# A change to a kernel

A Trainium2 kernel in raw Bass. Each change is traced through the code before it is run; then its result is given, and at the end why.

## The kernel

This version passes the check below. Parts that the changes do not touch are left out, as marked.

~~~python
import numpy as np
import concourse.bass as bass
from concourse import mybir
from contextlib import ExitStack
f32 = mybir.dt.float32
f16 = mybir.dt.float16
bf16 = mybir.dt.bfloat16
i32 = mybir.dt.int32
u8 = mybir.dt.uint8
u16 = mybir.dt.uint16
ALU = mybir.AluOpType
ACT = mybir.ActivationFunctionType
AX = mybir.AxisListType
P = 128
NB, S, D = 64, 32, 512
TOK = NB * S
DC = D // P
TB = 4
TW = TOK // TB
NT = TW // P
TT = TOK // P
MODES = 64
LA, LC = 16, 32
PAD = P
KROW = PAD + D
GH = 2
HG = S // GH
ADAPT = 16
GB = 4
GX = 4
NGR = (NB + ADAPT * (GB - 1)) // GB
HID = 1376
HCH = [min(P, HID - P * c) for c in range((HID + P - 1) // P)]
NH = len(HCH)
E, R = 8, 16
BOT, RDIM, NSLOT, VB = 64, 48, 128, 32
RANK = 32
BLK = 64
HALF = 1408
SENT = 6
CMULT = LC + LA
ANCH = TOK // 2
# ... lines 43 to 46 left out
BOUNDS = ((NF4[:-1] + NF4[1:]) * np.float32(0.5)).astype(np.float32)
STEPS = (NF4[1:] - NF4[:-1]).astype(np.float32)
STEEP = 2.0 ** 40
ROUND = float(1.5 * 2 ** 23)
# ... lines 51 to 53 left out
TWO_PI = 2 * np.pi
PI_A = float(np.float32(6.28125))
PI_B = float(np.float32(np.round((TWO_PI - 6.28125) * 2 ** 21) / 2 ** 21))
PI_C = float(np.float32(TWO_PI - 6.28125 - PI_B))
C_ID = 0
C_MUL = C_ID + P
C_IOTA = C_MUL + CMULT
C_L = C_IOTA + P
C_PCOL = C_L + DC
C_BND = C_PCOL + 1
C_COLS = C_BND + len(BOUNDS)
def constants():
    c = np.zeros((P, C_COLS), np.float32)
    c[:, C_ID:C_ID + P] = np.eye(P)
    c[:, C_MUL:C_MUL + CMULT] = np.concatenate([np.arange(LC), LC * np.arange(LA)])
    c[:, C_IOTA:C_IOTA + P] = np.arange(P)
    p = np.arange(P)[:, None]
    c[:, C_L:C_L + DC] = np.arange(DC) * P + p
    c[:, C_PCOL] = np.arange(P)
    c[:, C_BND:] = -BOUNDS * np.float32(STEEP)
    diag = (np.arange(NB)[:, None] == (np.arange(TOK) // S)[None, :]).astype(np.float32)
    return c, diag
def build(nc, A, out):
    ctx = ExitStack()
    with ctx:
        def sb(name, shape, dt=f32):
            return ctx.enter_context(nc.sbuf_tensor(name, shape, dt))
        ps = ctx.enter_context(nc.psum_tensor("ps", [P, 8, 512], f32))
        kpad = nc.dram_tensor("kpad", [S, KROW], f32, kind="Internal")
        xkeep = nc.dram_tensor("xkeep", [P, DC, TOK], f32, kind="Internal")
        X = sb("X", [P, DC, TOK])
# ... lines 85 to 87 left out
        Y = yf.rearrange("p (c n) -> p c n", c=DC)
        uf = Up[:, :, :].rearrange("p c n -> p (c n)")
        uc = uf[:, 0:DC * TOK].rearrange("p (c n) -> p c n", c=DC)
        T = sb("T", [P, 2, GH, D])
# ... lines 92 to 96 left out
        def chunk(wf, c):
            return wf[:, c * DC * P:c * DC * P + DC * HCH[c]].rearrange("p (k h) -> p k h", k=DC)
# ... lines 99 to 108 left out
        NTR = LC + 2 * LA
        trig = w1f[:, 0:S * NTR].rearrange("p (h m) -> p h m", h=S)
        dec = w1f[:, S * NTR:S * (NTR + CMULT)].rearrange("p (h m) -> p h m", h=S)
        whole = w2f[:, 0:S * NTR].rearrange("p (h m) -> p h m", h=S)
        n0 = S * NTR
        pc = w2f[:, n0:n0 + S * LA].rearrange("p (h m) -> p h m", h=S)
        pq = w2f[:, n0 + S * LA:n0 + 2 * S * LA].rearrange("p (h m) -> p h m", h=S)
        n0 += 2 * S * LA
        HQ = S // 4
        ksb = w2f[:, n0:n0 + HQ * LC].rearrange("p (h m) -> p h m", h=HQ)
        kdk = w2f[:, n0 + HQ * LC:n0 + 2 * HQ * LC].rearrange("p (h m) -> p h m", h=HQ)
        n0 += 2 * HQ * LC
        sm = w2f[:, n0:n0 + 32 * S].rearrange("p (k h) -> p k h", h=S)
        zpad = w3f[0:S, 5120:5120 + PAD]
        strips = [T[:, i, :, :] for i in range(2)] + [
            w3f[:, 2048 + i * GH * D:2048 + (i + 1) * GH * D].rearrange("p (k l) -> p k l", k=GH) for i in range(3)]
        NS = len(strips)
        w0u = w1f[:, 4992:5504].bitcast(u8).rearrange("p (c o) -> p c o", c=DC)
        w0 = w3f[:, 0:2048].rearrange("p (c o) -> p c o", c=DC)
        h16a = acc[:, 0:1024].bitcast(u16).rearrange("p (c o) -> p c o", c=DC)
        h16b = raw[:, 1, 0:1024].bitcast(u16).rearrange("p (c o) -> p c o", c=DC)
# ... lines 130 to 145 left out
        NWS, WSINC = 3, [16, 32, 16]
        WS = [[w3f[:, o + c * D:o + (c + 1) * D] for c in range(k)] for o, k in ((DC * D, DC), (2 * DC * D, DC - 1), (0, DC))]
        WS[1].append(w1f[:, (NH - 3) * DC * P:(NH - 2) * DC * P])
        NG = 4
# ... lines 150 to 184 left out
        UPS = [(tb, c) for pair in range(0, TB, 2) for c in range(NH) for tb in (pair, pair + 1)]
        DOWNS = [(tb, c) for tb in range(TB) for c in range(NH)]
        in_u = [Up[:, i % DC, i // DC * TW:(i // DC + 1) * TW] for i in range(2 * DC)]
        RING = len(in_y) + len(in_x) + len(in_t) + len(in_u)
        T_FIRST = RING - len(in_t)
        slots, kept_x, after = {}, [], {}
# ... lines 191 to 207 left out
        X_FIRST = min(UPS.index(n) for n in kept_x)
        X_LAST = max(DOWNS.index(n) for n in kept_x)
        free = [0]
        def cut(n, parts=P):
            a = free[0]
            free[0] += n
            assert free[0] <= DC * TOK
            return uf[0:parts, a:a + n]
        def tiles(n, k, parts=P):
            return cut(n * k, parts).rearrange("p (t k) -> p t k", t=n)
# ... lines 218 to 232 left out
        PR = w1f[:, 0:TT * NSLOT].rearrange("p (t k) -> p t k", t=TT)
        PT = w1f[:, 2048:4096]
        SL, ZA, YM = 0, RANK, 2 * RANK
# ... lines 236 to 250 left out
        G = yf[:, TOK:2 * TOK]
# ... lines 252 to 257 left out
        lv = sb("lv", [P, TT])
        lvs = sb("lvs", [P, 2])
        lrn = sb("lrn", [P, TT])
        den = sb("den", [P, TT])
        gq = sb("gq", [P, 6, TT])
        s = {}
        for n in """l_zq g_xs d_nrm m_ready m_used g_nrm d_xs p_w16 a_rk a_v2 p_rke a_kk g_pad d_wz p_va a_va p_lgt a_lgt l_l3 a_w16 d_w16 d_ak d_rmx a_fo g_x2 l_cst l_s4 l_s5 l_w0 l_u l_x l_len l_ids l_kpz l_kp0 l_kp1 l_kp2 l_kp3 l_dsk g_dsk d_kz l_keep l_back l_strip0 l_strip1 l_strip2 l_strip3 l_strip4 l_raw0 l_raw1 l_wa0 l_wa1 l_wa2 l_late l_prep l_l3w
                l_sml l_diag l_bm l_out d_sl
                v_step d_ones d_zp0 d_ang a_ang d_pp p_k d_k d_w0 p_conv d_conv p_ffn0 d_x1
                d_oneh p_ord d_ord p_ad ad_out  d_dq p_qt a_qt p_gu a_silu d_h p_down d_x2
                p_prep a_v1 p_v2 p_lg d_gl a_ge d_gate p_ha a_ha p_gx d_hg p_c2 a_c2 g_xc
                p_tr d_st p_q a_q p_gup a_gu p_lr a_lr p_sc d_am a_pr a_lv p_lv a_sg d_un a_gt
                d_pn p_pt a_pt p_aux d_x3 p_za a_zt d_yd d_ys a_yg d_gex p_gb a_g d_zg p_sl d_mx g_mx d_lg3 a_e3 d_th a_mk
                d_w3 p_wt a_wt p_pm d_zp p_o d_o""".split():
            s[n] = ctx.enter_context(nc.semaphore(n))
        block = ctx.enter_context(nc.Block())
        UNITS = [(1, c) for c in range(NH)] + [(3, q) for q in range(4)]
        NU = len(UNITS)
        LEV = len(BOUNDS)
        PARTS = LEV * NU
        NCV, NF0, NAD = 10, 26, 57
        UP_A = 18
        BANKS0 = [4, 5, 0, 1, 2, 3]
        BANKS_AUX = [6, 7, 4, 5]
        BANKS3 = [2, 3, 6, 7, 4, 5, 0, 1]
        QB = np.cumsum([0] + [2 if k == 1 else (NH + 3) // 4 for k, _ in UNITS]).tolist()
        K_CONV = [min(max(g - 4, 0), NCV) for g in range(HG)]
        K_FFN0 = [NCV + min(2 * (n + 1), NF0) for n in range(TB * DC)]
        AD_LAST = K_FFN0[-1] + NAD
        K_AD = [K_FFN0[-1] + (a + 1) * NAD // ADAPT for a in range(ADAPT)]
        W12 = LEV * NH
        K_UP = [AD_LAST - (-(W12 - AD_LAST) * (n + 1) // UP_A) if n < UP_A else
# ... lines 290 to 292 left out
        def normed(eng, u):
            if u == 0:
                eng.wait_ge(s["g_nrm"], 1)
            else:
                eng.wait_ge(s["d_nrm"], u)
        QBANK = [6 + i % 2 if i < QB[2] else 4 + i % 4 for i in range(QB[NU])]
        def free_bank(i):
            return max([j + 1 for j in range(i) if QBANK[j] == QBANK[i]], default=0)
        def parts_of(K, i, first=0):
            return range(K[i - 1] if i else first, K[i])
        def units_between(a, b):
            return [u for u in range(NU) if a < LEV * (u + 1) <= b]
        def turns_ffn0(n):
            return units_between(K_FFN0[n - 3] if n >= 3 else 0, K_FFN0[n - 2]) if n >= 2 else []
        def turns_ad(a):
            if a == 0:
                return []
            return units_between(K_AD[a - 2] if a >= 2 else K_FFN0[-1], K_AD[a - 1]) + (
                units_between(K_AD[a - 1], K_AD[a]) if a == ADAPT - 1 else [])
        def turns_up(n):
            late = [u for u in units_between(AD_LAST, PARTS)]
            at = {u: min(next(i for i in range(RING) if K_UP[i] >= LEV * (u + 1)) + (1 if u == NU - 2 else 2), RING - 1)
                  for u in late}
            return [u for u in late if at[u] == n]
        def unit_shape(u):
            return (HCH[UNITS[u][1]], 2 * D) if UNITS[u][0] == 1 else (P, HALF)
        def acc_of(u):
            return acc if u % 2 == 0 else tf if u >= 3 else acc_early
        def banks_before(u):
            return QB[u - 1] if u >= 2 else 0
# ... lines 323 to 343 left out
        def down_bank(tb):
            return 4 - 4 * (tb % 2)
        def tok(tb):
            return slice(tb * TW, (tb + 1) * TW)
        def tile(tb, t):
            return slice(tb * TW + t * P, tb * TW + (t + 1) * P)
        @block.sync
        def _(sp):
            halves = [slice(half * MODES, (half + 1) * MODES) for half in range(2)]
            sp.dma_start(sm[:, 0, :], A["log_dt"].partition_broadcast(P)).then_inc(s["l_s4"], 16)
            for r in halves:
                sp.dma_start(sm[r, 1, :], A["log_A_real"]).then_inc(s["l_s4"], 16)
                sp.dma_start(sm[r, 2, :], A["A_imag"]).then_inc(s["l_s4"], 16)
            sp.dma_start(cst[:, :], A["const"]).then_inc(s["l_cst"], 16)
            for r in halves:
                sp.dma_start(sm[r, 3, :], A["C_re"]).then_inc(s["l_s5"], 16)
                sp.dma_start(sm[r, 4, :], A["C_im"]).then_inc(s["l_s5"], 16)
            sp.dma_start(leni[:, 0, :], A["len0"].partition_broadcast(P)).then_inc(s["l_len"], 16)
            sp.dma_start(leni[:, 1, :], A["len3"].partition_broadcast(P)).then_inc(s["l_len"], 16)
            sp.dma_start(w0u, A["w0"].bitcast(u8).rearrange("(c p) o -> p c o", p=P)).then_inc(s["l_w0"], 16)
            sp.dma_start(wsc[:, :], A["w0scale"].partition_broadcast(P)).then_inc(s["l_w0"], 16)
            for c in range(DC):
                sp.dma_start(uc[:, c, :], A["xconv"][c]).then_inc(s["l_u"], 16)
            def load_unit(u):
                kind, c = UNITS[u]
                if u >= 2:
                    sp.wait_ge(s["m_ready"], 15 * (u - 1))
                    sp.wait_ge(s[f"l_raw{u % 2}"], 32 * (u // 2))
                slot = raw[:, u % 2, :]
                got = s[f"l_raw{u % 2}"]
                if kind == 1:
                    h = HCH[c]
                    sp.dma_start(slot[0:h, 0:D], A["w1"][c * P:c * P + h, :]).then_inc(got, 16)
                    sp.dma_start(slot[0:h, D:2 * D], A["w2"][c * P:c * P + h, :]).then_inc(got, 16)
                else:
                    g, q = c // 2, c % 2
                    o = q * (2 * HID - HALF)
                    for k in range(2):
                        cols = slice(k * HALF // 2, (k + 1) * HALF // 2)
                        sp.dma_start(slot[:, cols], A["w3"][g * P:(g + 1) * P, o + cols.start:o + cols.stop]
                                     ).then_inc(got, 16)
            load_unit(0)
            sp.dma_start(X[:, :, :], A["xT"].rearrange("(c p) n -> p c n", p=P)).then_inc(s["l_x"], 16)
            kv = kpad.ap()
            sp.wait_ge(s["d_zp0"], 1)
            sp.dma_start(kv[:, 0:PAD], zpad).then_inc(s["l_kpz"], 16)
            sp.wait_ge(s["g_dsk"], 1)
            for q in range(4):
                sp.dma_start(sm[q * 32:q * 32 + 1, 5, 0:HQ], A["Dskip"][q * HQ:(q + 1) * HQ].rearrange("(a h) -> a h", a=1)
                             ).then_inc(s["l_dsk"], 16)
            kr = kv[:, PAD:KROW].rearrange("h (a c) -> a h c", a=LA)
            sp.wait_ge(s["d_k"], 1)
            for q in range(4):
                sp.dma_start(kr[:, q * HQ:(q + 1) * HQ, :], ksb[q * 32:q * 32 + LA, :, :]).then_inc(s[f"l_kp{q}"], 16)
            sp.wait_ge(s["l_kpz"], 16)
            for g in range(HG):
                if g >= NS:
                    sp.wait_ge(s["p_conv"], g - NS + 1)
                    sp.wait_ge(s[f"l_strip{g % NS}"], 16 * (g // NS))
                if g * GH % HQ == 0:
                    sp.wait_ge(s[f"l_kp{g * GH // HQ}"], 16)
                sp.dma_start(strips[g % NS], bass.AP(kpad, g * GH * KROW + 1, [[1, P], [KROW, GH], [1, D]])
                             ).then_inc(s[f"l_strip{g % NS}"], 16)
                if g == NS - 1:
                    sp.wait_ge(s["d_w0"], 1)
                    load_unit(1)
                for u in units_between(K_CONV[g - NS - 1] if g > NS else 0, K_CONV[g - NS]) if g >= NS else []:
                    load_unit(u + 2)
            def keep(tb):
                sp.wait_ge(s["d_x1"], (tb + 1) * DC)
                sp.dma_start(xkeep.ap()[:, :, tok(tb)], X[:, :, tok(tb)]).then_inc(s["l_keep"], 16)
            def load_adapter(a):
                w = a % NWS
                if w == 1:
                    sp.dma_start(w3f[:, 2 * DC * D:2 * DC * D + (DC - 1) * D].rearrange("p (c o) -> p c o", c=DC - 1),
                                 A["wa"][a][0:(DC - 1) * P, :].rearrange("(c p) o -> p c o", p=P)).then_inc(s["l_wa1"], 16)
                    sp.dma_start(WS[1][DC - 1], A["wa"][a][(DC - 1) * P:, :]).then_inc(s["l_wa1"], 16)
                else:
                    o = DC * D if w == 0 else 0
                    sp.dma_start(w3f[:, o:o + DC * D].rearrange("p (c o) -> p c o", c=DC),
                                 A["wa"][a].rearrange("(c p) o -> p c o", p=P)).then_inc(s[f"l_wa{w}"], 16)
            sp.wait_ge(s["p_conv"], HG)
            load_adapter(0)
            load_adapter(1)
# ... lines 428 to 480 left out
        def _(pool):
            nc.gpsimd.memset(sm[:, 5, :], 0.0).then_inc(s["g_dsk"], 1)
            nc.gpsimd.memset(kdk, 0.0).then_inc(s["g_dsk"], 1)
            pool.dma_start(idc_i[:, :], A["ids"].rearrange("(n a) -> n a", a=1)).then_inc(s["l_ids"], 16)
            pool.dma_start(idr_i[:, :], A["ids"].partition_broadcast(NB)).then_inc(s["l_ids"], 16)
            for dst, src in ((l2r[:, :, :], A["wr"].rearrange("(c p) o -> p c o", p=P)), (rq48[:, :], A["wrq"]),
                             (akT[0:BOT, :], A["akT"]),
                             (akT[BOT:BOT + 1, :], A["log_rel"].partition_broadcast(1)),
                             (kk[BOT:BOT + 1, 0:NSLOT], A["log_rel"].partition_broadcast(1)),
                             (bu1[:, :], A["bu1"].rearrange("(n a) -> n a", a=1)), (wu2[:, :], A["wu2"]),
                             (gsc[:, 0:1], A["gate_w1"].partition_broadcast(P)),
                             (gsc[:, 1:2], A["gate_bias"].partition_broadcast(P)),
                             (gsc[:, 2:3], A["bu2"].partition_broadcast(P)),
                             (b3[:, :], A["b3"]), (b8[:, :], A["b3row"][0:E].partition_broadcast(P)),
                             (lim[:, :], A["lim"]), (limT[:, :], A["limT"]),
                             (cw[hi64, :], A["conv_w"].partition_broadcast(NB)),
                             (lc_i[hi64, :], A["len3"].rearrange("(n a) -> n a", a=1))):
                pool.dma_start(dst, src).then_inc(s["l_sml"], 16)
            for q in range(4):
                src = A["lang"][q]
                pool.dma_start(lan_i[q * S:(q + 1) * S, :], src.partition_broadcast(S)).then_inc(s["l_sml"], 16)
            pool.wait_ge(s["l_dsk"], 64)
            pool.wait_ge(s["g_dsk"], 2)
            nc.gpsimd.tensor_copy(kdk[:, :, 0], sm[:, 5, 0:HQ]).then_inc(s["g_dsk"], 1)
            h, w = unit_shape(0)
            pool.wait_ge(s["d_rmx"], 1)
            r = raw[0:h, 0, 0:w].rearrange("p (n k) -> p n k", k=BLK)
            nc.gpsimd.tensor_tensor(r, r, rmax[0:h, 0:w // BLK].unsqueeze(2).to_broadcast([h, w // BLK, BLK]),
                                    ALU.mult).then_inc(s["g_nrm"], 1)
            pool.wait_ge(s["d_ord"], 1)
            first = [pool.value_load(order[0:1, GX + i:GX + i + 1], min_val=0, max_val=NB - 1) for i in range(12)]
            pool.wait_ge(s["d_x1"], TB * DC)
            pool.sem_inc(s["g_xs"], GX - GB + 1)
            for i, b in enumerate(first):
                pool.tensor_copy(Y[:, :, (GX + i) * S:(GX + i + 1) * S], X[:, :, bass.ds(b * S, S)]).then_inc(s["g_xs"], 1)
            with pool.Fori(GX // 4 + 3, NB // 4) as t:
                bs = [pool.value_load(order[0:1, bass.ds(t * 4 + i, 1)], min_val=0, max_val=NB - 1) for i in range(4)]
                for i, b in enumerate(bs):
                    pool.tensor_copy(Y[:, :, bass.ds(t * (4 * S) + i * S, S)], X[:, :, bass.ds(b * S, S)]).then_inc(s["g_xs"], 1)
            nc.gpsimd.memset(Yp[:, DC * TOK:], 0.0).then_inc(s["g_xs"], GB)
            pool.wait_ge(s["l_back"], 16 * TB)
            for tb in range(TB - 2):
                pool.wait_ge(s["a_fo"], tb + 1)
                with pool.Fori(0, TW // S // 4) as t:
                    bs = [pool.value_load(order[0:1, bass.ds(t * 4 + (tb * (TW // S) + i), 1)], min_val=0, max_val=NB - 1)
                          for i in range(4)]
                    for i, b in enumerate(bs):
                        pool.tensor_tensor(X[:, :, bass.ds(b * S, S)], X[:, :, bass.ds(b * S, S)],
                                           fo[tb][:, :, bass.ds(t * (4 * S) + i * S, S)], ALU.add
                                           ).then_inc(s["g_x2"], 1)
            pool.wait_ge(s["p_down"], TB * NH)
            nc.gpsimd.memset(wz[:, :, 2 * E:ZA], 0.0).then_inc(s["g_pad"], 1)
            nc.gpsimd.memset(w3f[0:YM, 0:TOK], 0.0).then_inc(s["g_pad"], 1)
            for tb in range(TB):
                pool.wait_ge(s["a_c2"], tb + 1)
                pool.wait_ge(s["p_c2"], tb + 1)
                nc.gpsimd.tensor_tensor(X[:, :, tok(tb)], X[:, :, tok(tb)], Y[:, :, tok(tb)], ALU.add
                                        ).then_inc(s["g_xc"], 1)
            pool.wait_ge(s["d_mx"], 1)
            nc.gpsimd.partition_all_reduce(gm2, mx2, P, bass.bass_isa.ReduceOp.absmax).then_inc(s["g_mx"], 1)
        NSML = 16 * 20
        @block.scalar
        def _(act):
            act.wait_ge(s["d_ang"], 1)
            nc.scalar.activation(dec, dec, ACT.Exp).then_inc(s["a_ang"], 1)
            turn1 = float(np.float32(2 * 3.1415925))
            nc.scalar.activation(sm[:, 10, :], sm[:, 13, :], ACT.Sin, scale=-turn1).then_inc(s["a_ang"], 1)
            nc.scalar.activation(sm[:, 11, :], sm[:, 8, :], ACT.Sin, scale=turn1).then_inc(s["a_ang"], 1)
            nc.scalar.activation(sm[:, 12, :], sm[:, 8, :], ACT.Sin, scale=turn1 / 2).then_inc(s["a_ang"], 1)
            act.wait_ge(s["d_ang"], 2)
            nc.scalar.activation(trig, whole, ACT.Sin, scale=-turn1).then_inc(s["a_ang"], 1)
            def level(m):
                u, i = divmod(m, LEV)
                h, w = unit_shape(u)
                normed(act, u)
                if m >= 2:
                    act.wait_ge(s["m_used"], m - 1)
                nc.scalar.activation(above[0:h, m % 2, 0:w], raw[0:h, u % 2, 0:w], ACT.Relu,
                                     scale=STEEP, bias=cst[0:h, C_BND + i:C_BND + i + 1]).then_inc(s["m_ready"], 1)
            def evac_quant(u):
                for m, pairs in enumerate(quant_dests(u)):
                    act.wait_ge(s["p_qt"], QB[u] + m + 1)
                    for dst, src in pairs:
                        last = nc.scalar.activation(dst, src, ACT.Copy)
                    last.then_inc(s["a_qt"], 1)
# ... lines 566 to 590 left out
            def layer1_out(tb):
                act.wait_ge(s["p_down"], (tb + 1) * NH)
                b0 = down_bank(tb)
                nc.scalar.activation(fo[tb], ps[:, b0:b0 + 4, :], ACT.Copy).then_inc(s["a_fo"], 1)
# ... lines 595 to 623 left out
            def logits(tb):
                act.wait_ge(s["p_lgt"], tb + 1)
                if tb:
                    act.wait_ge(s["p_lg"], tb)
                nc.scalar.activation(lgT, ps[:, 1, 0:P], ACT.Copy).then_inc(s["a_lgt"], 1)
            def rank_in(tb):
                act.wait_ge(s["p_ha"], tb + 1)
                if tb:
                    act.wait_ge(s["d_hg"], tb)
                nc.scalar.activation(ha, ps[:, 0, :], ACT.Copy).then_inc(s["a_ha"], 1)
                act.wait_ge(s["d_gl"], tb + 1)
                nc.scalar.activation(ge, ge, ACT.Exp).then_inc(s["a_ge"], 1)
# ... lines 636 to 668 left out
            def turned(tb):
                act.wait_ge(s["p_pt"], tb + 1)
                nc.scalar.activation(PT[:, tok(tb)], ps[:, 4 + tb % 2, :], ACT.Copy).then_inc(s["a_pt"], 1)
            def slices(tb):
                act.wait_ge(s["p_za"], tb + 1)
                nc.scalar.activation(zt[:, tok(tb)], ps[0:YM, tb, :], ACT.Copy).then_inc(s["a_zt"], 1)
# ... lines 675 to 687 left out
            act.wait_ge(s["d_th"], 1)
            nc.scalar.activation(mk3, mk3, ACT.Sigmoid, scale=2.0).then_inc(s["a_mk"], 1)
            for k in range(2):
                act.wait_ge(s["p_wt"], k + 1)
                nc.scalar.activation(wT[:, k * 512:(k + 1) * 512], ps[0:E, k, :], ACT.Copy).then_inc(s["a_wt"], 1)
        @block.tensor
        def _(pe):
            def mm(o, l, r, start, stop, **kw):
                return nc.tensor.matmul(o, l, r, start=start, stop=stop, **kw)
            pe.wait_ge(s["d_pp"], 1)
            pe.wait_ge(s["d_kz"], 1)
            for i in range(HQ):
                for q in range(4):
                    h = q * HQ + i
                    last = mm(ps[q * 32:q * 32 + LA, 6, i * LC:(i + 1) * LC], pc[:, h, :], trig[:, h, 0:LC], True, True)
            last.then_inc(s["p_k"], 1)
            pe.wait_ge(s["l_cst"], 16)
            pe.wait_ge(s["d_ones"], 1)
            pe.wait_ge(s["d_oneh"], 1)
            mm(ps[0:1, 5, 0:NB], cst[0:NB, C_PCOL:C_PCOL + 1], oneh[:, 0:NB], True, True)
            mm(ps[0:1, 5, NB:NB + ADAPT + 1], ones[0:NB, 0:1], oneh[:, NB:], True, True).then_inc(s["p_ord"], 1)
            def turn_unit(u):
                kind, c = UNITS[u]
# ... lines 711 to 722 left out
                        groups.append([(ps[0:HCH[i], QBANK[n + m], (i - c0) * P:(i - c0 + 1) * P],
                                        acc[:, o + i * P:o + i * P + HCH[i]], P) for i in range(c0, min(c0 + 4, NH))])
                for m, group in enumerate(groups):
                    if free_bank(n + m):
                        pe.wait_ge(s["a_qt"], free_bank(n + m))
                    elif n + m < 2:
                        pe.wait_ge(s["d_k"], 1)
                    else:
                        pe.wait_ge(s["d_x1"], TB * DC)
                    for dst, src, h in group:
                        last = nc.tensor.transpose(dst, src, ident[0:h, 0:h])
                    last.then_inc(s["p_qt"], 1)
            pe.wait_ge(s["l_u"], 16 * DC)
            for g in range(HG):
                pe.wait_ge(s[f"l_strip{g % NS}"], 16 * (g // NS + 1))
                if g >= 6:
                    pe.wait_ge(s["d_conv"], g - 5)
# ... lines 740 to 747 left out
                last.then_inc(s["p_conv"], 1)
            pe.wait_ge(s["d_conv"], HG)
            pe.wait_ge(s["d_w0"], 1)
            pe.wait_ge(s["d_ord"], 1)
            bounds = []
# ... lines 753 to 783 left out
            def up(n):
                tb, c = UPS[n]
                h = HCH[c]
                if tb == 0:
                    pe.wait_ge(s["a_qt"], QB[c + 1])
                if n >= 2:
                    pe.wait_ge(s["d_h"], n - 1)
                for wf, bk in ((w1f, n % 2), (w2f, 2 + n % 2)):
                    for k in range(DC):
                        last = mm(ps[0:h, bk, :], chunk(wf, c)[:, k, :], Up[:, k, tok(tb)], k == 0, k == DC - 1)
                last.then_inc(s["p_gu"], 1)
            def down(n):
                tb, c = DOWNS[n]
                h = HCH[c]
                pe.wait_ge(s["d_h"], UPS.index((tb, c)) + 1)
                if c == 0 and tb >= 2:
                    pe.wait_ge(s["a_fo"], tb - 1)
                if c == 0 and tb == 1:
                    pe.wait_ge(s["d_h"], TB * NH)
                for oc in range(DC):
                    last = mm(ps[:, down_bank(tb) + oc, :], W3T[0:h, c, oc * P:(oc + 1) * P], slots[tb, c][0:h, :], c == 0, c == NH - 1)
                last.then_inc(s["p_down"], 1)
# ... lines 806 to 843 left out
            def logits(tb):
                if tb >= 2:
                    pe.wait_ge(s["a_q"], tb - 1)
                for c in range(DC):
                    for t in range(NT):
                        last = mm(ps[32 * t:32 * t + E, 1, 0:P], l2r[:, c, :], X[:, c, tile(tb, t)], c == 0, c == DC - 1)
                last.then_inc(s["p_lgt"], 1)
            def rank_in(tb):
                for c in range(DC):
                    last = mm(ps[:, 0, :], l2a[:, c, :], X[:, c, tok(tb)], c == 0, c == DC - 1)
                last.then_inc(s["p_ha"], 1)
            def turn_logits(tb):
                pe.wait_ge(s["a_lgt"], tb + 1)
                nc.tensor.transpose(ps[:, 2, 0:P], lgT, ident).then_inc(s["p_lg"], 1)
# ... lines 858 to 924 left out
            def slices(tb):
                if tb == 0:
                    pe.wait_ge(s["a_q"], TB)
                if tb == 2:
                    pe.wait_ge(s["d_st"], TT)
                pe.wait_ge(s["g_xc"], tb + 1)
                for c in range(DC):
                    mm(ps[:, tb, :], wz[:, c, :], X[:, c, tok(tb)], c == 0, False)
            def slices_aux(tb):
                pe.wait_ge(s["a_pt"], tb + 1)
                mm(ps[:, tb, :], va, PT[:, tok(tb)], False, True).then_inc(s["p_za"], 1)
            def turn_probs(tb):
                pe.wait_ge(s["d_pn"], tb + 1)
                if tb >= 2:
                    pe.wait_ge(s["a_pt"], tb - 1)
                for t in range(NT):
                    last = nc.tensor.transpose(ps[:, 4 + tb % 2, t * P:(t + 1) * P], PR[:, tb * NT + t, :], ident)
                last.then_inc(s["p_pt"], 1)
# ... lines 943 to 954 left out
            def aux(n):
                tb, oc = n // DC, n % DC
                if n >= 4:
                    pe.wait_ge(s["d_x3"], n - 3)
                mm(ps[:, BANKS_AUX[n % 4], :], v2[:, oc * P:(oc + 1) * P], PT[:, tok(tb)], True, True).then_inc(s["p_aux"], 1)
# ... lines 960 to 976 left out
            def spread_gate(tb):
                pe.wait_ge(s["d_gex"], tb + 1)
                if tb >= 2:
                    pe.wait_ge(s["a_g"], tb - 1)
                else:
                    pe.wait_ge(s["a_zt"], tb + 1)
                    pe.wait_ge(s["d_yd"], tb + 1)
                mm(ps[:, tb % 2, :], ones[:, :], gex[tb], True, True).then_inc(s["p_gb"], 1)
            def ranks(tb):
                if tb == 0:
                    pe.wait_ge(s["a_wt"], 2)
                mm(ps[:, tb // 2, tb % 2 * 256:tb % 2 * 256 + 256], lim4[:, :], wT[:, tb * 256:(tb + 1) * 256], True, True
                   ).then_inc(s["p_pm"], 1)
            def lift(n):
                tb, oc = n // DC, n % DC
                pe.wait_ge(s["d_zp"], tb + 1)
                g = slice(oc * RANK, (oc + 1) * RANK)
                mm(ps[:, BANKS3[n % 8], :], bm4[g, :], zq[g, tok(tb)], False, True).then_inc(s["p_o"], 1)
# ... lines 995 to 1026 left out
        def _(dve):
            V = nc.vector
            count = [0]
            def link(ins):
                count[0] += 1
                ins.then_inc(s["v_step"], 1)
                dve.wait_ge(s["v_step"], count[0])
            def tt(o, a, b, op):
                link(V.tensor_tensor(o, a, b, op))
            def ts(o, a, x, y, op0, op1):
                link(V.tensor_scalar(o, a, x, y, op0, op1))
            def stt(o, a, x, b, op0, op1):
                link(V.scalar_tensor_tensor(out=o, in0=a, scalar=x, in1=b, op0=op0, op1=op1))
            V.memset(ones[:, :], 1.0).then_inc(s["d_ones"], 1)
            V.memset(zpad, 0.0).then_inc(s["d_zp0"], 1)
            V.memset(ps[:, 6, 0:HQ * LC], 0.0).then_inc(s["d_kz"], 1)
            dve.wait_ge(s["l_s4"], 80)
            sl_ = [sm[:, i, :] for i in range(32)]
            ldt, lar, aim, cre, cim = sl_[0:5]
            def expm1(x, y, one, w):
                k, r, p, sc_ = w
                ts(k, x, LOG2E, ROUND, ALU.mult, ALU.add)
                ts(k, k, ROUND, -126.0, ALU.subtract, ALU.max)
                stt(r, k, -LN2_HI, x, ALU.mult, ALU.add)
                stt(r, k, -LN2_LO, r, ALU.mult, ALU.add)
                ts(p, r, 1.0 / 40320, None, ALU.mult, ALU.bypass)
                for c in (1.0 / 5040, 1.0 / 720, 1.0 / 120, 1.0 / 24, 1.0 / 6, 0.5, 1.0):
                    stt(p, p, c, r, ALU.add, ALU.mult)
                ts(sc_.bitcast(i32), k, 127.0, float(2 ** 23), ALU.add, ALU.mult)
                tt(p, p, sc_, ALU.mult)
                if one:
                    ts(sc_, sc_, -1.0, None, ALU.add, ALU.bypass)
                tt(y, p, sc_, ALU.add)
# ... lines 1060 to 1072 left out
            ts(sl_[9], f_, 0.25, None, ALU.add, ALU.bypass)
            ts(n_, sl_[9], ROUND, None, ALU.add, ALU.bypass)
            stt(n_, n_, ROUND, sl_[9], ALU.subtract, ALU.subtract)
            dve.wait_ge(s["l_cst"], 16)
            mul = cst[:, C_MUL:C_MUL + CMULT].unsqueeze(1).to_broadcast([P, S, CMULT])
            V.tensor_tensor(dec, a_.unsqueeze(2).to_broadcast([P, S, CMULT]), mul, ALU.mult).then_inc(s["d_ang"], 1)
            tt(trig[:, :, 0:CMULT], f_.unsqueeze(2).to_broadcast([P, S, CMULT]), mul, ALU.mult)
            ts(trig[:, :, CMULT:], trig[:, :, LC:CMULT], 0.25, None, ALU.add, ALU.bypass)
            ts(trig[0:MODES, :, 0:LC], trig[0:MODES, :, 0:LC], 0.25, None, ALU.add, ALU.bypass)
            ts(whole, trig, ROUND, None, ALU.add, ALU.bypass)
            V.scalar_tensor_tensor(out=whole, in0=whole, scalar=ROUND, in1=trig, op0=ALU.subtract, op1=ALU.subtract
                                   ).then_inc(s["d_ang"], 1)
            expm1(a_, sl_[18], True, [sl_[19], sl_[20], sl_[21], sl_[22]])
            em1 = sl_[18]
            dve.wait_ge(s["a_ang"], 4)
            dve.wait_ge(s["l_s5"], 64)
            cb, sb_, hb = sl_[10], sl_[11], sl_[12]
            t1, t2, zr, zi, dn, rr, ri, yr, yi, cr, ci = sl_[19:30]
# ... lines 1091 to 1100 left out
            def cmul(xr, xi, ar, ai, br, bi):
                tt(t1, ar, br, ALU.mult)
                tt(t2, ai, bi, ALU.mult)
                tt(xr, t1, t2, ALU.subtract)
                tt(t1, ar, bi, ALU.mult)
                tt(t2, ai, br, ALU.mult)
                tt(xi, t1, t2, ALU.add)
            cmul(yr, yi, cre, cim, zr, zi)
            cmul(cr, ci, yr, yi, rr, ri)
            al, be = sl_[30], sl_[31]
            lo, hi = slice(0, MODES), slice(MODES, P)
            ts(al[lo], cr[lo], 2.0, None, ALU.mult, ALU.bypass)
            ts(al[hi], ci[hi], -2.0, None, ALU.mult, ALU.bypass)
            ts(be[lo], ci[lo], -2.0, None, ALU.mult, ALU.bypass)
            ts(be[hi], cr[hi], -2.0, None, ALU.mult, ALU.bypass)
            dve.wait_ge(s["a_ang"], 5)
            tt(trig[:, :, 0:LC], trig[:, :, 0:LC], dec[:, :, 0:LC], ALU.mult)
            tt(pc, trig[:, :, CMULT:], al.unsqueeze(2).to_broadcast([P, S, LA]), ALU.mult)
            tt(pq, trig[:, :, LC:CMULT], be.unsqueeze(2).to_broadcast([P, S, LA]), ALU.mult)
            tt(pc, pc, pq, ALU.add)
            V.tensor_tensor(pc, pc, dec[:, :, LC:], ALU.mult).then_inc(s["d_pp"], 1)
            dve.wait_ge(s["p_k"], 1)
            dve.wait_ge(s["g_dsk"], 3)
            V.tensor_tensor(ksb, ps[:, 6, 0:HQ * LC].rearrange("p (h c) -> p h c", c=LC), kdk, ALU.add).then_inc(s["d_k"], 1)
            dve.wait_ge(s["l_ids"], 32)
            link(V.tensor_copy(idc[:, :], idc_i[:, :]))
            link(V.tensor_copy(keyr[:, :], idr_i[:, :]))
            ts(idc[:, :], idc[:, :], 0.0, float(ADAPT - 1), ALU.max, ALU.min)
            ts(keyr[:, :], keyr[:, :], 0.0, float(ADAPT - 1), ALU.max, ALU.min)
            stt(keyc[:, :], idc[:, :], float(NB), cst[0:NB, C_PCOL:C_PCOL + 1], ALU.mult, ALU.add)
# ... lines 1131 to 1136 left out
            def start_unit(u):
                h, w = unit_shape(u)
                nb = w // BLK
                dve.wait_ge(s[f"l_raw{u % 2}"], 32 * (u // 2 + 1))
                r = raw[0:h, u % 2, 0:w].rearrange("p (n k) -> p n k", k=BLK)
                am_ = amax[0:h, u % 2, 0:nb]
                if u == 1:
                    normed(dve, 0)
                link(V.tensor_reduce(am_, r, AX.X, ALU.max, apply_absolute_value=True))
                link(V.tensor_scalar(rmax[0:h, 0:nb], am_, 0.0, None, ALU.is_equal))
                tt(rmax[0:h, 0:nb], rmax[0:h, 0:nb], am_, ALU.add)
                V.reciprocal(rmax[0:h, 0:nb], rmax[0:h, 0:nb]).then_inc(s["d_rmx"], 1)
                dve.wait_ge(s["d_rmx"], u + 1)
                if u == 0:
                    return
                V.tensor_tensor(r, r, rmax[0:h, 0:nb].unsqueeze(2).to_broadcast([h, nb, BLK]), ALU.mult
                                ).then_inc(s["d_nrm"], 1)
                normed(dve, u)
            def level(m):
                u, i = divmod(m, LEV)
                h, w = unit_shape(u)
                ac = acc_of(u)[0:h, 0:w]
                if m == LEV:
                    for q in range(4):
                        dve.wait_ge(s[f"l_kp{q}"], 16)
                if i == 0 and banks_before(u):
                    dve.wait_ge(s["p_qt"], banks_before(u))
                if i == 5 and u + 1 < NU:
                    start_unit(u + 1)
                dve.wait_ge(s["m_ready"], m + 1)
                src = above[0:h, m % 2, 0:w]
                if i == 0:
                    V.tensor_scalar(ac, src, float(STEPS[0]), float(NF4[0]), ALU.min, ALU.add
                                    ).then_inc(s["m_used"], 1)
                else:
                    V.scalar_tensor_tensor(out=ac, in0=src, scalar=float(STEPS[i]), in1=ac,
                                           op0=ALU.min, op1=ALU.add).then_inc(s["m_used"], 1)
                dve.wait_ge(s["m_used"], m + 1)
                if i == LEV - 1:
                    nb = w // BLK
                    acb = ac.rearrange("p (n k) -> p n k", k=BLK)
                    V.tensor_tensor(acb, acb, amax[0:h, u % 2, 0:nb].unsqueeze(2).to_broadcast([h, nb, BLK]), ALU.mult
                                    ).then_inc(s["d_dq"], 1)
                    dve.wait_ge(s["d_dq"], u + 1)
            def conv_out(g):
                dve.wait_ge(s["p_conv"], g + 1)
                V.tensor_tensor(Y.rearrange("p c (b s) -> p c s b", s=S)[:, :, g * GH:(g + 1) * GH, :],
                                ps[:, g % 6, :].rearrange("p (c k b) -> p c k b", c=DC, k=GH),
                                mnat[:, :, :].unsqueeze(2).to_broadcast([P, DC, GH, NB]), ALU.mult
                                ).then_inc(s["d_conv"], 1)
            start_unit(0)
            dve.wait_ge(s["l_w0"], 32)
            link(V.tensor_copy(h16a, w0u))
            link(V.tensor_scalar(h16b, h16a, 0x7F, 7, ALU.bitwise_and, ALU.logical_shift_left))
            link(V.tensor_scalar(h16a, h16a, 0x80, 8, ALU.bitwise_and, ALU.logical_shift_left))
            link(V.tensor_tensor(h16a, h16a, h16b, ALU.bitwise_or))
            V.tensor_scalar(w0, h16a.bitcast(f16), 256.0, None, ALU.mult).then_inc(s["d_w0"], 1)
            dve.wait_ge(s["p_ord"], 1)
            link(V.tensor_copy(order[:, 0:NB], ps[0:1, 5, 0:NB]))
            n_, m_, w_, e_ = (cnt[:, i, :] for i in range(4))
            link(V.tensor_copy(gord[:, 0:ADAPT + 1], ps[0:1, 5, NB:NB + ADAPT + 1]))
            tt(n_, gord[:, 1:ADAPT + 1], gord[:, 0:ADAPT], ALU.subtract)
            ts(m_, n_, 1.0 / GB, 0.5 - 0.5 / GB, ALU.mult, ALU.add)
# ... lines 1200 to 1214 left out
            stt(gord[:, ADAPT + 1:], giota, float(GB), gord[:, ADAPT + 1:], ALU.mult, ALU.add)
            V.tensor_copy(order[:, NB:], gord[:, :]).then_inc(s["d_ord"], 1)
            dve.wait_ge(s["l_len"], 32)
            link(V.tensor_copy(lenf[:, :, :], leni[:, :, :]))
            for c in range(DC):
                link(V.tensor_scalar(mnat[:, c, :], lenf[:, 0, :], cst[:, C_L + c:C_L + c + 1], None, ALU.is_gt))
            for g in range(HG):
                for k in parts_of(K_CONV, g):
                    level(k)
                conv_out(g)
            dve.wait_ge(s["l_x"], 16)
            for n in range(TB * DC):
                tb, oc = n // DC, n % DC
                if n == (TB - 1) * DC:
                    first = [dve.value_load(order[0:1, i:i + 1], min_val=0, max_val=NB - 1) for i in range(GX)]
                for k in parts_of(K_FFN0, n, K_CONV[-1]):
                    level(k)
# ... lines 1232 to 1235 left out
            for i, b in enumerate(first):
                dve.tensor_copy(Y[:, :, i * S:(i + 1) * S], X[:, :, bass.ds(b * S, S)]).then_inc(s["d_xs"], 1)
            dve.wait_ge(s["d_conv"], HG)
            for c in range(DC):
                link(V.tensor_scalar(mnat[:, c, :], lenf[:, 1, :], cst[:, C_L + c:C_L + c + 1], None, ALU.is_gt))
# ... lines 1241 to 1243 left out
            def hidden(n):
                h = HCH[UPS[n][1]]
                dve.wait_ge(s["a_silu"], n + 1)
                if n >= RING:
                    dve.wait_ge(s["p_down"], after[n] + 1)
                if n == T_FIRST:
                    dve.wait_ge(s["p_qt"], QB[NU - 1])
                if n == X_FIRST:
                    dve.wait_ge(s["l_keep"], 16 * TB)
                    dve.wait_ge(s["g_xs"], NB - GB + 1)
                V.tensor_tensor(slots[UPS[n]][0:h, :], sg[n % 2][0:h, :], ps[0:h, 2 + n % 2, :], ALU.mult
                                ).then_inc(s["d_h"], 1)
# ... lines 1256 to 1291 left out
            V.tensor_scalar(akT[0:BOT, :], akT[0:BOT, :], float(BOT ** -0.5), None, ALU.mult).then_inc(s["d_ak"], 1)
# ... lines 1293 to 1313 left out
            V.tensor_copy(wz[:, :, YM:], mnat[:, :, :]).then_inc(s["d_wz"], 1)
            dve.wait_ge(s["l_l3w"], 16)
            V.tensor_copy(wz[:, :, 0:E], l3w[:, :, 0:E]).then_inc(s["d_wz"], 1)
# ... lines 1317 to 1366 left out
            def add_aux(tb):
                for oc in range(DC):
                    n = tb * DC + oc
                    dve.wait_ge(s["p_aux"], n + 1)
                    V.tensor_tensor(X[:, oc, tok(tb)], X[:, oc, tok(tb)], ps[:, BANKS_AUX[n % 4], :], ALU.add
                                    ).then_inc(s["d_x3"], 1)
# ... lines 1373 to 1437 left out
def kernel(**inputs):
# ... lines 1439 to 1469 left out
    arrays, A = {}, {}
    for name, a in lay.items():
        a = _np.ascontiguousarray(a)
        arrays[f"in_{name}"] = a
        A[name] = nc.dram_tensor(f"in_{name}", a.shape, _mybir.dt.from_np(a.dtype), kind="ExternalInput").ap()
    out = nc.dram_tensor("out_T", (D, TOK), f32, kind="ExternalOutput").ap()
# ... lines 1476 to 1479 left out
~~~

## The check

Each version is built for the chip and then run in the instruction-level simulator with its race detector on. The run must end, and the outputs must be finite and agree with the reference within bounds. A version can fail by a data race, a semaphore race, a deadlock, NaN or inf, wrong values, a read of memory that it has not written, or a refusal by the build. The simulator fills memory that was never written with NaN and refuses most reads of bytes that still belong to an earlier tile.

## Change 1, to the kernel above

~~~diff
--- before.py
+++ after.py
@@ -114,7 +114,7 @@
         pc = w2f[:, n0:n0 + S * LA].rearrange("p (h m) -> p h m", h=S)
         pq = w2f[:, n0 + S * LA:n0 + 2 * S * LA].rearrange("p (h m) -> p h m", h=S)
         n0 += 2 * S * LA
-        HQ = S // 4
+        HQ, HF, HE = S // 4, S // 2, S // 8
         ksb = w2f[:, n0:n0 + HQ * LC].rearrange("p (h m) -> p h m", h=HQ)
         kdk = w2f[:, n0 + HQ * LC:n0 + 2 * HQ * LC].rearrange("p (h m) -> p h m", h=HQ)
         n0 += 2 * HQ * LC
@@ -261,7 +261,7 @@
         den = sb("den", [P, TT])
         gq = sb("gq", [P, 6, TT])
         s = {}
-        for n in """l_zq g_xs d_nrm m_ready m_used g_nrm d_xs p_w16 a_rk a_v2 p_rke a_kk g_pad d_wz p_va a_va p_lgt a_lgt l_l3 a_w16 d_w16 d_ak d_rmx a_fo g_x2 l_cst l_s4 l_s5 l_w0 l_u l_x l_len l_ids l_kpz l_kp0 l_kp1 l_kp2 l_kp3 l_dsk g_dsk d_kz l_keep l_back l_strip0 l_strip1 l_strip2 l_strip3 l_strip4 l_raw0 l_raw1 l_wa0 l_wa1 l_wa2 l_late l_prep l_l3w
+        for n in """l_zq g_xs d_nrm m_ready m_used g_nrm d_xs p_w16 a_rk a_v2 p_rke a_kk g_pad d_wz p_va a_va p_lgt a_lgt l_l3 a_w16 d_w16 d_ak d_rmx a_fo g_x2 l_cst l_s4 l_s5 l_w0 l_u l_x l_len l_ids l_kpz l_kp0 l_kp1 l_kp2 l_kp3 l_kq0 l_kq1 l_kq2 l_kq3 l_dsk g_dsk d_kz l_keep l_back l_strip0 l_strip1 l_strip2 l_strip3 l_strip4 l_raw0 l_raw1 l_wa0 l_wa1 l_wa2 l_late l_prep l_l3w
                 l_sml l_diag l_bm l_out d_sl
                 v_step d_ones d_zp0 d_ang a_ang d_pp p_k d_k d_w0 p_conv d_conv p_ffn0 d_x1
                 d_oneh p_ord d_ord p_ad ad_out  d_dq p_qt a_qt p_gu a_silu d_h p_down d_x2
@@ -389,22 +389,27 @@
             sp.dma_start(kv[:, 0:PAD], zpad).then_inc(s["l_kpz"], 16)
             sp.wait_ge(s["g_dsk"], 1)
             for q in range(4):
-                sp.dma_start(sm[q * 32:q * 32 + 1, 5, 0:HQ], A["Dskip"][q * HQ:(q + 1) * HQ].rearrange("(a h) -> a h", a=1)
-                             ).then_inc(s["l_dsk"], 16)
+                sp.dma_start(sm[q * 32:q * 32 + 1, 5, 0:HQ].rearrange("p (f i) -> p f i", f=2),
+                             A["Dskip"].rearrange("(a f q i) -> a q f i", a=1, f=2, q=4)[:, q]).then_inc(s["l_dsk"], 16)
             kr = kv[:, PAD:KROW].rearrange("h (a c) -> a h c", a=LA)
-            sp.wait_ge(s["d_k"], 1)
-            for q in range(4):
-                sp.dma_start(kr[:, q * HQ:(q + 1) * HQ, :], ksb[q * 32:q * 32 + LA, :, :]).then_inc(s[f"l_kp{q}"], 16)
+            def store_k(f):
+                sp.wait_ge(s["d_k"], f + 1)
+                for q in range(4):
+                    h = f * HF + q * HE
+                    sp.dma_start(kr[:, h:h + HE, :], ksb[q * 32:q * 32 + LA, f * HE:(f + 1) * HE, :]).then_inc(s[f"l_k{'pq'[f]}{q}"], 16)
+            store_k(0)
             sp.wait_ge(s["l_kpz"], 16)
             for g in range(HG):
                 if g >= NS:
                     sp.wait_ge(s["p_conv"], g - NS + 1)
                     sp.wait_ge(s[f"l_strip{g % NS}"], 16 * (g // NS))
-                if g * GH % HQ == 0:
-                    sp.wait_ge(s[f"l_kp{g * GH // HQ}"], 16)
+                if g * GH % HE == 0:
+                    sp.wait_ge(s[f"l_k{'pq'[g * GH // HF]}{g * GH // HE % 4}"], 16)
                 sp.dma_start(strips[g % NS], bass.AP(kpad, g * GH * KROW + 1, [[1, P], [KROW, GH], [1, D]])
                              ).then_inc(s[f"l_strip{g % NS}"], 16)
-                if g == NS - 1:
+                if g == NS - 2:
+                    store_k(1)
+                if g == HG // 2:
                     sp.wait_ge(s["d_w0"], 1)
                     load_unit(1)
                 for u in units_between(K_CONV[g - NS - 1] if g > NS else 0, K_CONV[g - NS]) if g >= NS else []:
@@ -547,8 +552,10 @@
             nc.scalar.activation(sm[:, 10, :], sm[:, 13, :], ACT.Sin, scale=-turn1).then_inc(s["a_ang"], 1)
             nc.scalar.activation(sm[:, 11, :], sm[:, 8, :], ACT.Sin, scale=turn1).then_inc(s["a_ang"], 1)
             nc.scalar.activation(sm[:, 12, :], sm[:, 8, :], ACT.Sin, scale=turn1 / 2).then_inc(s["a_ang"], 1)
-            act.wait_ge(s["d_ang"], 2)
-            nc.scalar.activation(trig, whole, ACT.Sin, scale=-turn1).then_inc(s["a_ang"], 1)
+            for f in range(2):
+                hs = slice(f * HF, (f + 1) * HF)
+                act.wait_ge(s["d_ang"], f + 2)
+                nc.scalar.activation(trig[:, hs, :], whole[:, hs, :], ACT.Sin, scale=-turn1).then_inc(s["a_ang"], 1)
             def level(m):
                 u, i = divmod(m, LEV)
                 h, w = unit_shape(u)
@@ -694,13 +701,14 @@
         def _(pe):
             def mm(o, l, r, start, stop, **kw):
                 return nc.tensor.matmul(o, l, r, start=start, stop=stop, **kw)
-            pe.wait_ge(s["d_pp"], 1)
-            pe.wait_ge(s["d_kz"], 1)
-            for i in range(HQ):
-                for q in range(4):
-                    h = q * HQ + i
-                    last = mm(ps[q * 32:q * 32 + LA, 6, i * LC:(i + 1) * LC], pc[:, h, :], trig[:, h, 0:LC], True, True)
-            last.then_inc(s["p_k"], 1)
+            pe.wait_ge(s["d_kz"], 2)
+            for f in range(2):
+                pe.wait_ge(s["d_pp"], f + 1)
+                for i in range(HE):
+                    for q in range(4):
+                        h = f * HF + q * HE + i
+                        last = mm(ps[q * 32:q * 32 + LA, 6 + f, i * LC:(i + 1) * LC], pc[:, h, :], trig[:, h, 0:LC], True, True)
+                last.then_inc(s["p_k"], 1)
             pe.wait_ge(s["l_cst"], 16)
             pe.wait_ge(s["d_ones"], 1)
             pe.wait_ge(s["d_oneh"], 1)
@@ -726,7 +734,7 @@
                     if free_bank(n + m):
                         pe.wait_ge(s["a_qt"], free_bank(n + m))
                     elif n + m < 2:
-                        pe.wait_ge(s["d_k"], 1)
+                        pe.wait_ge(s["d_k"], 2)
                     else:
                         pe.wait_ge(s["d_x1"], TB * DC)
                     for dst, src, h in group:
@@ -1039,7 +1047,8 @@
                 link(V.scalar_tensor_tensor(out=o, in0=a, scalar=x, in1=b, op0=op0, op1=op1))
             V.memset(ones[:, :], 1.0).then_inc(s["d_ones"], 1)
             V.memset(zpad, 0.0).then_inc(s["d_zp0"], 1)
-            V.memset(ps[:, 6, 0:HQ * LC], 0.0).then_inc(s["d_kz"], 1)
+            for f in range(2):
+                V.memset(ps[:, 6 + f, 0:HE * LC], 0.0).then_inc(s["d_kz"], 1)
             dve.wait_ge(s["l_s4"], 80)
             sl_ = [sm[:, i, :] for i in range(32)]
             ldt, lar, aim, cre, cim = sl_[0:5]
@@ -1076,12 +1085,15 @@
             dve.wait_ge(s["l_cst"], 16)
             mul = cst[:, C_MUL:C_MUL + CMULT].unsqueeze(1).to_broadcast([P, S, CMULT])
             V.tensor_tensor(dec, a_.unsqueeze(2).to_broadcast([P, S, CMULT]), mul, ALU.mult).then_inc(s["d_ang"], 1)
-            tt(trig[:, :, 0:CMULT], f_.unsqueeze(2).to_broadcast([P, S, CMULT]), mul, ALU.mult)
-            ts(trig[:, :, CMULT:], trig[:, :, LC:CMULT], 0.25, None, ALU.add, ALU.bypass)
-            ts(trig[0:MODES, :, 0:LC], trig[0:MODES, :, 0:LC], 0.25, None, ALU.add, ALU.bypass)
-            ts(whole, trig, ROUND, None, ALU.add, ALU.bypass)
-            V.scalar_tensor_tensor(out=whole, in0=whole, scalar=ROUND, in1=trig, op0=ALU.subtract, op1=ALU.subtract
-                                   ).then_inc(s["d_ang"], 1)
+            def angles(f):
+                hs = slice(f * HF, (f + 1) * HF)
+                tt(trig[:, hs, 0:CMULT], f_[:, hs].unsqueeze(2).to_broadcast([P, HF, CMULT]), mul[:, hs, :], ALU.mult)
+                ts(trig[:, hs, CMULT:], trig[:, hs, LC:CMULT], 0.25, None, ALU.add, ALU.bypass)
+                ts(trig[0:MODES, hs, 0:LC], trig[0:MODES, hs, 0:LC], 0.25, None, ALU.add, ALU.bypass)
+                ts(whole[:, hs, :], trig[:, hs, :], ROUND, None, ALU.add, ALU.bypass)
+                V.scalar_tensor_tensor(out=whole[:, hs, :], in0=whole[:, hs, :], scalar=ROUND, in1=trig[:, hs, :],
+                                       op0=ALU.subtract, op1=ALU.subtract).then_inc(s["d_ang"], 1)
+            angles(0)
             expm1(a_, sl_[18], True, [sl_[19], sl_[20], sl_[21], sl_[22]])
             em1 = sl_[18]
             dve.wait_ge(s["a_ang"], 4)
@@ -1113,15 +1125,25 @@
             ts(al[hi], ci[hi], -2.0, None, ALU.mult, ALU.bypass)
             ts(be[lo], ci[lo], -2.0, None, ALU.mult, ALU.bypass)
             ts(be[hi], cr[hi], -2.0, None, ALU.mult, ALU.bypass)
-            dve.wait_ge(s["a_ang"], 5)
-            tt(trig[:, :, 0:LC], trig[:, :, 0:LC], dec[:, :, 0:LC], ALU.mult)
-            tt(pc, trig[:, :, CMULT:], al.unsqueeze(2).to_broadcast([P, S, LA]), ALU.mult)
-            tt(pq, trig[:, :, LC:CMULT], be.unsqueeze(2).to_broadcast([P, S, LA]), ALU.mult)
-            tt(pc, pc, pq, ALU.add)
-            V.tensor_tensor(pc, pc, dec[:, :, LC:], ALU.mult).then_inc(s["d_pp"], 1)
-            dve.wait_ge(s["p_k"], 1)
-            dve.wait_ge(s["g_dsk"], 3)
-            V.tensor_tensor(ksb, ps[:, 6, 0:HQ * LC].rearrange("p (h c) -> p h c", c=LC), kdk, ALU.add).then_inc(s["d_k"], 1)
+            def factors(f):
+                hs = slice(f * HF, (f + 1) * HF)
+                dve.wait_ge(s["a_ang"], 5 + f)
+                tt(trig[:, hs, 0:LC], trig[:, hs, 0:LC], dec[:, hs, 0:LC], ALU.mult)
+                tt(pc[:, hs, :], trig[:, hs, CMULT:], al[:, hs].unsqueeze(2).to_broadcast([P, HF, LA]), ALU.mult)
+                tt(pq[:, hs, :], trig[:, hs, LC:CMULT], be[:, hs].unsqueeze(2).to_broadcast([P, HF, LA]), ALU.mult)
+                tt(pc[:, hs, :], pc[:, hs, :], pq[:, hs, :], ALU.add)
+                V.tensor_tensor(pc[:, hs, :], pc[:, hs, :], dec[:, hs, LC:], ALU.mult).then_inc(s["d_pp"], 1)
+            def skip_term(f):
+                o = slice(f * HE, (f + 1) * HE)
+                dve.wait_ge(s["p_k"], f + 1)
+                dve.wait_ge(s["g_dsk"], 3)
+                V.tensor_tensor(ksb[:, o, :], ps[:, 6 + f, 0:HE * LC].rearrange("p (h c) -> p h c", c=LC), kdk[:, o, :], ALU.add
+                                ).then_inc(s["d_k"], 1)
+            factors(0)
+            angles(1)
+            skip_term(0)
+            factors(1)
+            skip_term(1)
             dve.wait_ge(s["l_ids"], 32)
             link(V.tensor_copy(idc[:, :], idc_i[:, :]))
             link(V.tensor_copy(keyr[:, :], idr_i[:, :]))
@@ -1159,6 +1181,7 @@
                 if m == LEV:
                     for q in range(4):
                         dve.wait_ge(s[f"l_kp{q}"], 16)
+                        dve.wait_ge(s[f"l_kq{q}"], 16)
                 if i == 0 and banks_before(u):
                     dve.wait_ge(s["p_qt"], banks_before(u))
                 if i == 5 and u + 1 < NU:
@@ -1185,12 +1208,6 @@
                                 mnat[:, :, :].unsqueeze(2).to_broadcast([P, DC, GH, NB]), ALU.mult
                                 ).then_inc(s["d_conv"], 1)
             start_unit(0)
-            dve.wait_ge(s["l_w0"], 32)
-            link(V.tensor_copy(h16a, w0u))
-            link(V.tensor_scalar(h16b, h16a, 0x7F, 7, ALU.bitwise_and, ALU.logical_shift_left))
-            link(V.tensor_scalar(h16a, h16a, 0x80, 8, ALU.bitwise_and, ALU.logical_shift_left))
-            link(V.tensor_tensor(h16a, h16a, h16b, ALU.bitwise_or))
-            V.tensor_scalar(w0, h16a.bitcast(f16), 256.0, None, ALU.mult).then_inc(s["d_w0"], 1)
             dve.wait_ge(s["p_ord"], 1)
             link(V.tensor_copy(order[:, 0:NB], ps[0:1, 5, 0:NB]))
             n_, m_, w_, e_ = (cnt[:, i, :] for i in range(4))
@@ -1218,10 +1235,20 @@
             link(V.tensor_copy(lenf[:, :, :], leni[:, :, :]))
             for c in range(DC):
                 link(V.tensor_scalar(mnat[:, c, :], lenf[:, 0, :], cst[:, C_L + c:C_L + c + 1], None, ALU.is_gt))
+            def dequantise_w0():
+                dve.wait_ge(s["l_w0"], 32)
+                link(V.tensor_copy(h16a, w0u))
+                link(V.tensor_scalar(h16b, h16a, 0x7F, 7, ALU.bitwise_and, ALU.logical_shift_left))
+                link(V.tensor_scalar(h16a, h16a, 0x80, 8, ALU.bitwise_and, ALU.logical_shift_left))
+                link(V.tensor_tensor(h16a, h16a, h16b, ALU.bitwise_or))
+                V.tensor_scalar(w0, h16a.bitcast(f16), 256.0, None, ALU.mult).then_inc(s["d_w0"], 1)
             for g in range(HG):
                 for k in parts_of(K_CONV, g):
                     level(k)
                 conv_out(g)
+                if g == 3:
+                    dequantise_w0()
+                    dve.wait_ge(s["d_w0"], 1)
             dve.wait_ge(s["l_x"], 16)
             for n in range(TB * DC):
                 tb, oc = n // DC, n % DC
~~~

### Trace

1. Hunks in order.
 - `HQ, HF, HE` = 8, 16, 4.
 - Semaphores `l_kq0..3` are added.
 - The `Dskip` loads into `sm[.,5,.]` are permuted.
 - `store_k(f)` writes `kpad` in halves. Strip gates select `l_kp*` or `l_kq*`, the second store sits at g=3, and `load_unit(1)` moves from g=4 to g=8.
 - ACT takes the sine of `whole` into `trig` in halves (`a_ang` 5 and 6).
 - PE fills PSUM banks 6 and 7. `turn_unit` waits for `d_k` 2.
 - DVE does two memsets, `angles`, `factors` and `skip_term` in halves.
 - `level(LEV)` also waits for `l_kq*`.
 - The w0 dequantisation moves to just after `conv_out(3)`.

2. Head mapping. PE uses `h = f * HF + q * HE + i`: f=0,q=0 gives 0..3, f=0,q=3 gives 12..15, f=1,q=3 gives 28..31. Each head of 32 occurs once. `skip_term(f)` puts bank 6+f into `ksb[:, f*4:(f+1)*4, :]`. `store_k` sends partitions 32q..32q+15 of that slice to rows `h:h + HE` with the same formula. The mapping agrees.

3. Does the skip constant follow the same layout? "(a f q i) -> a q f i" with 32 elements gives i=4, and `[:, q]` has shape [1,2,4], element f*16+4q+i. The destination `sm[32q, 5, 0:8]` viewed as (f i) is also [1,2,4]. `kdk[:, :, 0]` takes it at column 4f+i. `pool.wait_ge(s["l_dsk"], 64)` still matches four DMAs of 16, so every value lands on its own head.

4. PSUM. `LA` is 16, so each quadrant's upper 16 partitions are not written by a matmul. `skip_term` reads all 128 partitions, columns 0:128. The memsets cover `ps[:, 6 + f, 0:HE * LC]`, which is 128 columns in both banks, and PE waits for `d_kz` 2. Each matmul has start=True and no accumulation follows, so cleared bits do no harm. DVE reads bank 6 after `p_k` 1, and PE's next matmuls, behind `d_pp` 2, write bank 7. The Trainium skill's PSUM page makes collisions a matter of bank and quadrant, so separate banks are clean. The same page has matmuls complete in issue order, so the increment on `last` covers the half.

5. Who touches bank 7 next? Conv uses g % 6, the order matmuls use bank 5, and `QBANK` starts 6, 7. The first two transposes wait for `d_k` 2, which follows both reads. Bank 5 at conv g=5 against the `order` copy rests on omitted conv lines. The old g=4 gate on `d_w0` did not order it, since those copies came after `d_w0` on DVE.

6. Angle semaphores. `d_ang` reaches 1 at `dec`, 2 at `angles(0)`, 3 at `angles(1)`, all from DVE. ACT waits for 1, 2, 3. `a_ang` reaches 4 after the exponential and three sines, then 5 and 6, all from ACT. DVE waits for 4, 5, 6. Is there a cycle? `factors(0)` needs `a_ang` 5, which needs `d_ang` 2, already issued. `angles(1)` needs nothing from ACT. `factors(1)` needs `a_ang` 6, after `d_ang` 3. `skip_term(0)` needs `p_k` 1, after `d_pp` 1. There is no cycle.

7. Overlap in these halves. `trig` is w1f 0:2048 and `dec` 2048:3584. `angles(1)` writes heads 16..31 of `trig` and `whole`, while ACT's first half and PE's f=0 touch heads 0..15. The unlinked last write of `factors(0)` is `pc` heads 0..15, which `angles(1)` neither reads nor writes. Dependent operations within a half go through `link` or through an ACT wait. The unlinked `whole` product is read only by ACT behind `d_ang`. On DVE the next access to that `trig` half follows `a_ang`.

8. Does `f_` survive until `angles(1)`? It is now read after `expm1` and `cmul`. Between `angles(0)` and `angles(1)` the printed DVE writers use `sl_[18]` to `sl_[31]` and ACT writes slots 10 to 12. ACT's sine inputs are slots 8 and 13, and `ts(sl_[9], f_, 0.25` makes slot 9 the shifted copy of `f_`. The assignment of `f_` and the writes near line 1091 are left out; those printed writers avoid the low slots. This remains a small unknown. `mul` is in `cst`, which has no printed rewrite; `mul[:, hs, :]` slices a step-0 dimension of 32 to 16, matching [P, HF, CMULT].

9. Stores and strips. g=0 waits for `l_kp0`, g=2 `l_kp1`, g=4 `l_kp2`, g=6 `l_kp3`, g=8 `l_kq0`, g=14 `l_kq3`. Strip g reads heads 2g and 2g+1, all within a group of four. The last element is 1+127+511=639 of a 640 row, so it stays in its rows. `store_k(1)` is issued at g=3, before g=8 needs it. Its `d_k` 2 depends on no conv step, so sync cannot be held in a circle. `l_kpz` is awaited before the loop.

10. `ksb` lifetime. The stores read `ksb` in w2f. Unit 1's accumulation waits for all eight `l_kp`/`l_kq` semaphores at m == LEV. Evacuation of unit 0 into weight chunks follows `p_qt`, whose transposes wait for `d_k` 2. Its destinations are in omitted `quant_dests`. Chunk 0 ends at column 512, well below `ksb` at 3072.

11. Moved dequantisation. `h16a` is in `acc`, `h16b` in `raw[:, 1]`, `w0u` in w1f 4992:5504, `w0` in w3f 0:2048. Does a level use `acc` first? `K_CONV[4]` = 0 and `K_CONV[5]` = 1, so `level(0)` runs at g=5, after the g=3 block and its `d_w0` wait. Does a load overwrite `raw[:, 1]`? `load_unit(1)` waits for `d_w0`. Strips in w3f begin at column 2048 and end at 5120, clear of `w0`. The adapter loads wait for `p_conv` HG. An adapter load can overwrite w3f only after all conv; slots 0 and 1 begin at 2048 and 4096. `w0u` at 4992 is clear of `trig`, `dec` and WS[1]'s 4096:4608. `mnat` and `order` are live across the block, but they already had to survive levels in `acc` and the load of `raw[:, 1]`.

12. Does the later `load_unit(1)` starve DVE? `start_unit(1)` runs in `level(5)`, at g=10 (`K_CONV[10]`=6). Sync reaches g=8 on `p_conv` 4, then needs `d_w0`, set after `conv_out(3)`. PE for g=3 has no `d_conv` wait. The load is therefore issued without needing `conv_out(10)`. Units from 2 on load later: 15 parts exceed `K_CONV`'s maximum of 10, so no unit turns over inside conv and the order of `l_raw` increments holds.

13. PE waits for `d_w0` only after conv, and DVE sets it at g=3. Semaphore names stay near 165. No new SBUF is taken.

14. Weighing. No printed line leads to a fault. The riskiest new access is `angles(1)` writing `trig` and `whole` while ACT and PE work on the other half; disjoint `hs` slices and the `d_ang` 3 / `a_ang` 6 pair close it. The late write of `raw[:, 1]` and `acc` is closed by `d_w0` and by `K_CONV`. The residue is the omitted slot assignment of `f_`. The forecast is a pass.

Verdict before the run: it passes the check (chance of passing: 88 in 100).

### Result

The version passed the check.

## Why change 1 passed

A near version failed with a semaphore race:

~~~text
SemaphoreRace: SP (I-98) waits for semaphore $136 l_kp2 >= 16, which can be met by SP (I-83) (incremented it to 16) and also by SP (I-95) (incremented it to 32): on hardware the wait may pass after either.
~~~

From that version to this one:

~~~diff
--- before.py
+++ after.py
@@ -262,5 +262,5 @@
         gq = sb("gq", [P, 6, TT])
         s = {}
-        for n in """l_zq g_xs d_nrm m_ready m_used g_nrm d_xs p_w16 a_rk a_v2 p_rke a_kk g_pad d_wz p_va a_va p_lgt a_lgt l_l3 a_w16 d_w16 d_ak d_rmx a_fo g_x2 l_cst l_s4 l_s5 l_w0 l_u l_x l_len l_ids l_kpz l_kp0 l_kp1 l_kp2 l_kp3 l_dsk g_dsk d_kz l_keep l_back l_strip0 l_strip1 l_strip2 l_strip3 l_strip4 l_raw0 l_raw1 l_wa0 l_wa1 l_wa2 l_late l_prep l_l3w
+        for n in """l_zq g_xs d_nrm m_ready m_used g_nrm d_xs p_w16 a_rk a_v2 p_rke a_kk g_pad d_wz p_va a_va p_lgt a_lgt l_l3 a_w16 d_w16 d_ak d_rmx a_fo g_x2 l_cst l_s4 l_s5 l_w0 l_u l_x l_len l_ids l_kpz l_kp0 l_kp1 l_kp2 l_kp3 l_kq0 l_kq1 l_kq2 l_kq3 l_dsk g_dsk d_kz l_keep l_back l_strip0 l_strip1 l_strip2 l_strip3 l_strip4 l_raw0 l_raw1 l_wa0 l_wa1 l_wa2 l_late l_prep l_l3w
                 l_sml l_diag l_bm l_out d_sl
                 v_step d_ones d_zp0 d_ang a_ang d_pp p_k d_k d_w0 p_conv d_conv p_ffn0 d_x1
@@ -397,5 +397,5 @@
                 for q in range(4):
                     h = f * HF + q * HE
-                    sp.dma_start(kr[:, h:h + HE, :], ksb[q * 32:q * 32 + LA, f * HE:(f + 1) * HE, :]).then_inc(s[f"l_kp{q}"], 16)
+                    sp.dma_start(kr[:, h:h + HE, :], ksb[q * 32:q * 32 + LA, f * HE:(f + 1) * HE, :]).then_inc(s[f"l_k{'pq'[f]}{q}"], 16)
             store_k(0)
             sp.wait_ge(s["l_kpz"], 16)
@@ -405,5 +405,5 @@
                     sp.wait_ge(s[f"l_strip{g % NS}"], 16 * (g // NS))
                 if g * GH % HE == 0:
-                    sp.wait_ge(s[f"l_kp{g * GH // HE % 4}"], 16 * (g * GH // HF + 1))
+                    sp.wait_ge(s[f"l_k{'pq'[g * GH // HF]}{g * GH // HE % 4}"], 16)
                 sp.dma_start(strips[g % NS], bass.AP(kpad, g * GH * KROW + 1, [[1, P], [KROW, GH], [1, D]])
                              ).then_inc(s[f"l_strip{g % NS}"], 16)
@@ -1181,5 +1181,6 @@
                 if m == LEV:
                     for q in range(4):
-                        dve.wait_ge(s[f"l_kp{q}"], 32)
+                        dve.wait_ge(s[f"l_kp{q}"], 16)
+                        dve.wait_ge(s[f"l_kq{q}"], 16)
                 if i == 0 and banks_before(u):
                     dve.wait_ge(s["p_qt"], banks_before(u))
@@ -1248,4 +1249,5 @@
                 if g == 3:
                     dequantise_w0()
+                    dve.wait_ge(s["d_w0"], 1)
             dve.wait_ge(s["l_x"], 16)
             for n in range(TB * DC):
~~~

The version holds most narrowly at the stores into `kpad`. `store_k(1)` is issued when `g == NS - 2`, which is g=3, while stores of the first half may still be in flight. Strip g=4 (heads 8 and 9) then waits for the third store of `store_k(0)`. In this version that store alone increments `l_kp2`. The second half increments `l_kq2` through `s[f"l_k{'pq'[f]}{q}"]`, so `>= 16` has one meaning.

In the near version both halves incremented `l_kp{q}`. The message shows the result: the wait for `l_kp2 >= 16` can be met by I-83 or by I-95, which raise it to 16 and to 32: the q=2 stores of the two halves, the only printed instructions that increment it. `l_kp0` and `l_kp1` are awaited at g=0 and g=2, before the second store is issued, so `l_kp2` is the first exposed wait.

The rule comes from the message. The Trainium skill's DMA page supports it: with two DMAs in flight on one semaphore, a wait can pass before the first has fully landed, because the other's engine completions fill the count. On a chip strip 4 could then load stale rows (not run).

DVE's old wait for 32 became a wait for 16 on each of the eight semaphores, so it still covers both halves. The diff also adds a DVE wait on `d_w0` after `dequantise_w0()`; the message does not concern it.

The trace in hindsight. The forecast was right. Step 9 decided it: it gave each group of four heads its own `l_kp` or `l_kq` gate, waited on before the first strip that reads the group, and step 10 covered the wait on all eight. Neither step asked whether the second store could meet a first-half wait, which is the risk the near version exposed. Step 14 ranked the `angles(1)` overlap as riskiest instead. Steps 7 and 14 are also wrong to name ACT in that overlap: `factors(0)` waits for `a_ang` 5 before `angles(1)` is issued, so ACT's first half has already finished and only PE can be at work on heads 0..15.

Step 13 is false in one number: "Semaphore names stay near 165". The printed list holds 149.

Steps 5, 8 and 10 rested partly on left-out lines: the bank 5 order, the slot of `f_`, and `quant_dests`. The pass settles these for the simulator only.

To carry over. When one batch of DMA stores is split in two and the second is issued before every wait on the first, check that no semaphore is shared between the halves while a wait for the first half's count is still to come, unless the second half's increments are ordered after the first half's.
